# A change to a kernel

A Trainium2 kernel in raw Bass. Each change is traced through the code before it is run; then its result is given, and at the end why.

## The inputs

From the reference program:

~~~python
kernel_name = 'mk_pixart_seq_d1_seqx_r4_5fe24f'
~~~

The reference program's inputs, by name, type and shape:

~~~text
x: float32 [16, 256, 256]
cond_1024: float32 [16, 256]
ctx_1024: float32 [16, 256, 256]
L0_xcond_W_mod: float32 [256, 1536]
L0_xcond_b_mod: float32 [1536]
L0_xcond_W_qkv: float32 [256, 768]
L0_xcond_b_qkv: float32 [768]
L0_xcond_W_proj: float32 [256, 256]
L0_xcond_b_proj: float32 [256]
L0_xcond_W_qc: float32 [256, 256]
L0_xcond_b_qc: float32 [256]
L0_xcond_W_kvc: float32 [256, 512]
L0_xcond_b_kvc: float32 [512]
L0_xcond_W_cproj: float32 [256, 256]
L0_xcond_b_cproj: float32 [256]
L0_xcond_W_mlp1: float32 [256, 1024]
L0_xcond_b_mlp1: float32 [1024]
L0_xcond_W_mlp2: float32 [1024, 256]
L0_xcond_b_mlp2: float32 [256]
~~~

## The kernel

This version passes the check below. Parts that the changes do not touch are left out, as marked.

~~~python
import concourse.bass as bass
from concourse import mybir
from contextlib import ExitStack
fp32 = mybir.dt.float32
f32r = mybir.dt.float32r
ALU = mybir.AluOpType
ACT = mybir.ActivationFunctionType
AXIS = mybir.AxisListType
B, N, H, NH, MLP = 16, 256, 256, 16, 1024
HD = H // NH
CB = H // 128
NB = N // 128
FB = MLP // 128
PAIRS = NH // 2
EPS = 1e-6
SCALE = HD ** -0.5
HI, LO = 0, 1
PLAN = {
    "A": [("scan_x", 0, 0, 0), ("attend_y", -2, 0, 0),
          ("split_y1", -2, 0, 0),
          ("stats_c", -1, 0, 0),
          ("up0", -3, 0, 1), ("up1", -3, 0, 1),
          ("pv_x3", -1, 1, 1),
          ("max_y1", -2, 2, 2),
          ("norm_x1", -1, 2, 2),
          ("apply_c", -1, 3, 3),
          ("out_x", -1, 4, 4),
          ("stats_y", -1, 5, 5),
          ("T_c", -1, 5, 6),
          ("pv_y0", -2, 5, 6), ("up2", -3, 6, 7), ("up3", -3, 6, 7), ("apply_y", -1, 7, 7),
          ("split_x0", 0, 8, 8),
          ("k_y", -1, 8, 9), ("T_y", -1, 8, 9),
          ("pv_y1", -2, 9, 9), ("max_x0", 0, 9, 10),
          ("q_y", -1, 10, 11), ("v_x", 0, 12, 12),
          ("norm_y0", -2, 12, 13), ("pv_y2", -2, 13, 13)],
    "B": [("scan_y", -1, 0, 0), ("attend_x", 0, 0, 0),
          ("split_x1", 0, 0, 0),
          ("stats_x", 1, 0, 0),
          ("down0", -3, 0, 1),
          ("pv_y3", -2, 1, 1),
          ("max_x1", 0, 2, 2),
          ("norm_y1", -2, 2, 2), ("apply_x", 1, 3, 3),
          ("out_y", -2, 4, 4),
          ("stats_m", -2, 5, 5), ("pv_x0", 0, 5, 5),
          ("T_x", 1, 6, 6), ("apply_m", -2, 7, 7),
          ("k_x", 1, 8, 8), ("split_y0", -1, 8, 8),
          ("q_x", 1, 9, 9), ("T_m", -2, 9, 10),
          ("pv_x1", 0, 9, 9), ("max_y0", -1, 10, 11),
          ("v_y", -1, 11, 12),
          ("norm_x0", 0, 12, 13), ("pv_x2", 0, 13, 13), ("down1", -3, 14, 15)],
}
STAGES = [(name, shift) for section in "AB" for name, shift, _, _ in PLAN[section]]
RANK = {name: i for i, (name, _) in enumerate(STAGES)}
SHIFT = dict(STAGES)
FIRST, LAST = -1, B + 2
LOOP = (4, B - 1)
UPS = [f"up{u}" for u in range(FB // 2)]
ACT_USES = {n: 1 for n in ("T_y", "T_c", "q_y", "k_y", "T_x", "T_m", "q_x", "k_x", *UPS)}
BANK_USES = ACT_USES | {n: 1 for n in ("out_x", "max_x0", "max_x1", "v_x", "out_y", "max_y0", "max_y1", "v_y",
                                       "down0", "down1")}
SCANS = {"scan_x": NH, "scan_y": NH}
ATTENDS = {"attend_x": NH, "attend_y": NH}
GROUPS = {f"pv_{s}{g}": 1 for s in "xy" for g in range(4)}
HALVES = {f"norm_{s}{h}": 1 for s in "xy" for h in range(2)}
NORMS = {"stats_c": 1, "stats_y": 1, "stats_m": 1, "stats_x": 1}
LOADS = {"x": {"q_x": 12}, "y": {"q_y": 12}}
MAXIMA = {"split_x0": 1, "split_x1": 1, "split_y0": 1, "split_y1": 1}
ROWS = [{"max_x0": 2, "max_y0": 2}, {"max_x1": 2, "max_y1": 2}]
LINKS = {n: 1 for n in ("stats_c", "stats_y", "stats_x", "stats_m", "T_x", "T_m", *MAXIMA)}
def build(nc, x, cond, ctx_in, W_mod, b_mod, W_qkv, b_qkv, W_proj, b_proj, W_qc, b_qc, W_kvc, b_kvc,
          W_cproj, b_cproj, W_mlp1, b_mlp1, W_mlp2, b_mlp2, out):
    def before(per, t, stage):
        def at(step, clamp):
            total = 0
            for name, n in per.items():
                ran = step + SHIFT[name] + (1 if RANK[name] < RANK[stage] else 0)
                total += n * (min(max(ran, 0), B) if clamp else ran)
            return total
        if isinstance(t, int):
            return at(t, True)
        slope = at(1, False) - at(0, False)
        base = at(0, False)
        return t * slope + base if slope else base
    def bank_of(t, stage, use):
        return (before(BANK_USES, t if isinstance(t, int) else LOOP[0], stage) + use) % 2
    def wait(eng, sem, value):
        if not isinstance(value, int) or value > 0:
            eng.wait_ge(sem, value)
    def head_of(half, g, j):
        return (2 * (2 * half + g) + j // 2) + PAIRS * (j % 2)
    es = ExitStack()
    with es:
        def sb(name, shape, dt=fp32):
            return es.enter_context(nc.sbuf_tensor(name, shape, dt))
        def sem(name):
            return es.enter_context(nc.semaphore(name))
        def dram(name, shape, dt=fp32):
            return nc.dram_tensor(name, shape, dt, kind="Internal").ap()
        WT = sb("WT", [128, 2, 4 * 2048], f32r)
        def weight(start, blocks, cols):
            return [WT[:, part, start:start + blocks * cols].rearrange("p (c n) -> p c n", c=blocks)
                    for part in (HI, LO)]
        w_qkv = weight(0, CB, 3 * H)
        w_qc = weight(1536, CB, H)
        w_kvc = weight(2048, CB, 2 * H)
        w_proj = weight(3072, 2, H)
        w_cproj = weight(3584, 2, H)
        w_mlp1 = weight(4096, CB, MLP)
        w_mlp2 = weight(6144, FB, H)
        QS = {s: sb(f"QS_{s}", [128, PAIRS, N], f32r) for s in "xy"}
        KS = {s: sb(f"KS_{s}", [128, PAIRS, N], f32r) for s in "xy"}
        V = {s: sb(f"V_{s}", [128, NB, NH, 32]) for s in "xy"}
        P = sb("P", [128, 8, NB, N])
        SQ = sb("SQ", [128, 2, 2, N], f32r)
        SK = sb("SK", [128, 2, 2, N], f32r)
        xT_x = sb("xT_x", [128, 2, CB, N], f32r)
        xT_y = sb("xT_y", [128, 2, CB, N], f32r)
        xT_c = sb("xT_c", [128, 2, CB, N], f32r)
        xT_m = sb("xT_m", [128, 2, CB, N], f32r)
        HH = sb("HH", [128, 2, FB, N], f32r)
        HF = sb("HF", [128, 2, 2, N])
# ... lines 122 to 133 left out
        PT = sb("PT", [128, 2, 8, 32])
        PN = sb("PN", [128, 8, 2, HD])
        PO = sb("PO", [128, N])
        OT = sb("OT", [128, 2, 2, N], f32r)
        rsum = sb("rsum", [128, 2, 8])
        MX = sb("MX", [128, NB, 2, 2, PAIRS // 2])
        MH = sb("MH", [128, 2, NB, 2, 2, PAIRS // 2], f32r)
        MT = [sb(f"MT{i}", [NH, N], f32r) for i in range(2)]
# ... lines 142 to 169 left out
        scan_bank = [es.enter_context(nc.psum_tensor(f"scan{i}", [128, 512], fp32)) for i in range(2)]
        score_bank = [es.enter_context(nc.psum_tensor(f"score{i}", [128, 512], fp32)) for i in range(2)]
        pv_bank = [es.enter_context(nc.psum_tensor(f"pv{i}", [128, 512], fp32)) for i in range(2)]
        bank = [es.enter_context(nc.psum_tensor(f"bank{i}", [128, 512], fp32)) for i in range(2)]
# ... lines 174 to 201 left out
        s_exp = sem("s_exp")
        s_pv = sem("s_pv")
        s_pv_read = sem("s_pv_read")
        s_OT = sem("s_OT")
# ... lines 206 to 226 left out
            def turned(lo, hi):
                return (dst[:, lo:hi].rearrange("p (b d h) -> p b h d", d=HD, h=PAIRS // 2),
                        src[:, lo:hi].rearrange("p (b h d) -> p b h d", d=HD, h=PAIRS // 2))
            def plain(lo, hi):
                return dst[:, lo:hi], src[:, lo:hi]
# ... lines 232 to 238 left out
        def steps(eng, step):
            for t in range(FIRST, LOOP[0]):
                yield_step(step, t)
            with eng.Fori(LOOP[0], LOOP[1]) as t:
                step(t, lambda name: True)
            for t in range(LOOP[1], LAST + 1):
                yield_step(step, t)
        def yield_step(step, t):
            step(t, lambda name: 0 <= t + SHIFT[name] < B)
        def section(letter, t, has, slot, tasks, column=2):
            for s in range(NH):
                slot(s)
                for stage in PLAN[letter]:
                    name = stage[0]
                    if stage[column] == s and name in tasks and has(name):
                        tasks[name](t)
        MODC, QKVC, QCC, KVCC, MLPC = 0, 12, 18, 20, 24
        PARTS = ((HI, HI), (HI, LO), (LO, HI))
        @block.sync
        def _(sp):
# ... lines 259 to 270 left out
                sp.dma_start(dst[:, :], src.partition_broadcast(128)).then_inc(s_const, 16)
            def load_weights(i):
                if i < 2:
                    sp.wait_ge(s_mod, 2)
                else:
                    sp.wait_ge(s_weight_lo, i - 1)
                to = stage_w[:, (i % 2) * 2048:(i % 2 + 1) * 2048]
                if i == 0:
                    sp.dma_start(to[:, 0:1536].rearrange("p (c n) -> p c n", c=CB),
                                 W_qkv.rearrange("(c p) n -> p c n", p=128)).then_inc(s_weight[i], 16)
                    sp.dma_start(to[:, 1536:2048].rearrange("p (c n) -> p c n", c=CB),
                                 W_qc.rearrange("(c p) n -> p c n", p=128)).then_inc(s_weight[i], 16)
                elif i == 1:
                    sp.dma_start(to[:, 0:1024].rearrange("p (c n) -> p c n", c=CB),
                                 W_kvc.rearrange("(c p) n -> p c n", p=128)).then_inc(s_weight[i], 16)
                    for k, w in enumerate((W_proj, W_cproj)):
                        dst = to[:, 1024 + 512 * k:1536 + 512 * k].rearrange("p (c n) -> p c n", c=2)
                        for g in range(2):
                            for j in range(4):
                                row = 32 * j + HD * g
                                for half in range(2):
                                    head = head_of(half, g, j)
                                    sp.dma_start(dst[row:row + HD, half, :],
                                                 w[head * HD:(head + 1) * HD, :]).then_inc(s_weight[i], 16)
                elif i == 2:
                    sp.dma_start(to.rearrange("p (c n) -> p c n", c=CB),
                                 W_mlp1.rearrange("(c p) n -> p c n", p=128)).then_inc(s_weight[i], 16)
                else:
                    sp.dma_start(to.rearrange("p (c n) -> p c n", c=FB),
                                 W_mlp2.rearrange("(c p) n -> p c n", p=128)).then_inc(s_weight[i], 16)
            sp.wait_ge(s_modC, 1)
            sp.dma_start(d_mod.rearrange("b p k -> p b k"), mod_all[:, :, :]).then_inc(s_modD, 16)
            load_weights(0)
            sp.wait_ge(s_modC, 2)
            sp.dma_start(d_gate, gate_all).then_inc(s_modD, 16)
            sp.wait_ge(s_modD, 32)
            def stack(t, s, which, half):
                src, dst, parts = {"q": (SQ, QS[s], (HI, HI, LO)), "k": (SK, KS[s], (HI, LO, HI))}[which]
                if half == 0:
                    sp.wait_ge(s_bank_done, before(BANK_USES, t, f"{which}_{s}") + 1)
                for par in range(2):
                    for c, part in enumerate(parts):
                        row = 64 * par + HD * c
                        sp.dma_start(dst[row:row + HD, 4 * half:4 * half + 4, :].bitcast(fp32),
                                     src[64 * half:64 * half + 64, part, par, :].bitcast(fp32))\
                            .then_inc(s_load[s][half], 16)
            def second_halves(t, s, attend, has):
                wait(sp, s_score_full, before(ATTENDS, t, attend) + (NH if has(attend) else 0))
                stack(t, s, "k", 1)
                stack(t, s, "q", 1)
            def rows(t, s, half):
                sp.wait_ge(s_bank_done, before(BANK_USES, t, f"max_{s}{half}") + 1)
                for par in range(2):
                    row = 64 * par + 3 * HD
                    sp.dma_start(QS[s][row:row + 2, 4 * half:4 * half + 4, :].bitcast(fp32),
                                 MT[half][8 * par:8 * par + 8, :].bitcast(fp32)).then_inc(s_row[half], 16)
            def step(t, has):
                if has("down0"):
                    wait(sp, s_y, (t - 3) * 2)
                    sp.dma_start(gate_m[:, :], d_gate[t - 3, H:2 * H].partition_broadcast(128)).then_inc(s_gate_m, 16)
                if has("max_y1"):
                    rows(t, "y", 1)
                if has("T_m"):
                    sp.dma_start(mod_m[:, :], d_mod[t - 2, :, 4:8]).then_inc(s_modm, 16)
                if has("scan_x"):
                    wait(sp, s_x1, t)
                    sp.dma_start(gate_a[:, :], d_gate[t, 0:H].partition_broadcast(128)).then_inc(s_gate_a, 16)
                if has("scan_x"):
                    wait(sp, s_xn_c, t)
                    sp.dma_start(c_in[:, :, :], ctx_in[t].rearrange("(a p) c -> p a c", p=128)).then_inc(s_c, 16)
                if has("k_y"):
                    stack(t, "y", "k", 0)
                if has("max_x0"):
                    rows(t, "x", 0)
                if has("q_y"):
                    stack(t, "y", "q", 0)
                if has("stats_x"):
                    wait(sp, s_x_bias, t + 1)
                    sp.dma_start(x_in[:, :, :], x[t + 1].rearrange("(a p) c -> p a c", p=128)).then_inc(s_x, 16)
                    sp.dma_start(mod_x[:, :], d_mod[t + 1, :, 0:4]).then_inc(s_modx, 16)
                if isinstance(t, int) and t == FIRST:
                    load_weights(1)
                    load_weights(2)
                if has("q_y"):
                    second_halves(t, "y", "attend_y", has)
                if isinstance(t, int) and t == 0:
                    load_weights(3)
                if has("max_x1"):
                    rows(t, "x", 1)
                if has("k_x"):
                    stack(t, "x", "k", 0)
                    stack(t, "x", "q", 0)
                if has("max_y0"):
                    rows(t, "y", 0)
                if has("q_x"):
                    second_halves(t, "x", "attend_x", has)
                if has("down1"):
                    sp.wait_ge(s_y, (t - 3) * 2 + 2)
                    sp.dma_start(out[t - 3].rearrange("(a p) c -> p a c", p=128), y[:, :, :]).then_inc(s_out, 16)
            steps(sp, step)
            sp.wait_ge(s_out, 16 * B)
        @block.gpsimd
        def _(pool):
            nc.gpsimd.memset(ident[:, :], 0.0).then_inc(s_pool, 1)
            pool.wait_ge(s_pool, 1)
            nc.gpsimd.affine_select(out=ident[:, :], in_=ident[:, :], compare_op=ALU.not_equal, fill=1.0, base=0,
                                    pattern=[[-1, 128]], channel_multiplier=1).then_inc(s_ident, 1)
            nc.gpsimd.memset(V["x"][:, :, :, :], 1.0)
            nc.gpsimd.memset(V["y"][:, :, :, :], 1.0).then_inc(s_ident, 1)
            nc.gpsimd.memset(KS["x"][:, :, :].bitcast(fp32), 1.0)
            nc.gpsimd.memset(KS["y"][:, :, :].bitcast(fp32), 1.0).then_inc(s_ident, 1)
            nc.gpsimd.memset(eps[:, :], EPS)
            nc.gpsimd.memset(minus_half[:, :], -0.5).then_inc(s_ident, 1)
            pool.wait_ge(s_ident, 4)
            pool.wait_ge(s_const, 16 * 5)
            def deviation(t, stage, n):
                pool.wait_ge(s_mv, before(NORMS, t, stage) + 1)
                nc.gpsimd.tensor_tensor(var_eps[:, 0:n], mv[:, 0:n, 1], eps[:, 0:n], ALU.add).then_inc(s_eps, 1)
                pool.wait_ge(s_eps, before(NORMS, t, stage) + 1)
                nc.gpsimd.tensor_tensor(rstd[:, 0:n], var_eps[:, 0:n], minus_half[:, 0:n], ALU.pow).then_inc(s_rstd, 1)
            def hidden_low(t, u):
                pool.wait_ge(s_bank_done, before(BANK_USES, t, f"up{u}") + 1)
                nc.gpsimd.tensor_tensor(HH[:, LO, 2 * u:2 * u + 2, :], HF[:, u % 2, :, :],
                                        HH[:, HI, 2 * u:2 * u + 2, :].bitcast(fp32),
                                        ALU.subtract).then_inc(s_hidden_lo, 1)
            def step(t, has):
                if has("stats_c"):
                    deviation(t, "stats_c", 2)
                if has("up0"):
                    hidden_low(t, 0)
                    hidden_low(t, 1)
                if has("stats_y"):
                    deviation(t, "stats_y", 2)
                if has("up0"):
                    hidden_low(t, 2)
                    hidden_low(t, 3)
                if has("scan_x"):
                    pool.wait_ge(s_gate_a, t * 16 + 16)
                    nc.gpsimd.tensor_tensor(gb_a[:, :], gate_a[:, :], bc_proj[:, :], ALU.mult).then_inc(s_gb_a, 1)
                    pool.wait_ge(s_x, t * 16 + 16)
                    pool.wait_ge(s_gb_a, t + 1)
                    for a in range(NB):
                        last = nc.gpsimd.tensor_tensor(x_bias[:, a, :], x_in[:, a, :], gb_a[:, :], ALU.add)
                    last.then_inc(s_x_bias, 1)
                if has("up0"):
                    pool.wait_ge(s_gate_m, (t - 3) * 16 + 16)
                    nc.gpsimd.tensor_tensor(gb_m[:, :], gate_m[:, :], bc_mlp2[:, :], ALU.mult).then_inc(s_gb_m, 1)
                    pool.wait_ge(s_gb_m, t - 2)
                    for a in range(NB):
                        last = nc.gpsimd.tensor_tensor(x2_bias[:, a, :], x2[:, a, :], gb_m[:, :], ALU.add)
                    last.then_inc(s_x2_bias, 1)
                if has("stats_x"):
                    deviation(t, "stats_x", 2)
                if has("stats_m"):
                    deviation(t, "stats_m", 2)
                if has("stats_y"):
                    for a in range(NB):
                        last = nc.gpsimd.tensor_tensor(x1_bias[:, a, :], x1[:, a, :], bc_cproj[:, :], ALU.add)
                    last.then_inc(s_x1_bias, 1)
            steps(pool, step)
        @block.tensor
        def _(pe):
            pe.wait_ge(s_ident, 3)
            pe.wait_ge(s_small, 16 * 8)
            pe.wait_ge(s_bias_rows, 1)
            nc.tensor.transpose(scan_bank[0][:, 0:32], bias_rows, ident[0:32, 0:32])
            nc.tensor.transpose(scan_bank[0][:, 32:64], turned_rows, ident[0:32, 0:32])
            pe.wait_ge(s_silu, 1)
            for c in range(CB):
                last = nc.tensor.transpose(scan_bank[1][:, c * B:(c + 1) * B],
                                           cond_sb[:, 2, c * 128:(c + 1) * 128], ident[0:B, 0:B])
            last.then_inc(s_startT, 1)
            pe.wait_ge(s_startC, 1)
            pe.wait_ge(s_wmod, 16)
            wmod = P[:, :, :, :].rearrange("p a b c -> p (a b c)")[:, 0:CB * 6 * H].rearrange("p (c n) -> p c n", c=CB)
            for k, blk in enumerate((0, 1, 2, 3, 6, 7, 8, 9)):
                for c in range(CB):
                    last = nc.tensor.matmul(score_bank[0][:, k * B:(k + 1) * B], wmod[:, c, blk * 128:(blk + 1) * 128],
                                            silu_T[:, c, :], start=(c == 0), stop=(c == CB - 1))
            last.then_inc(s_mod, 1)
            for i in range(2):
                for c in range(CB):
                    last = nc.tensor.matmul(score_bank[1][0:B, i * H:(i + 1) * H], silu_T[:, c, :],
                                            wmod[:, c, (3 * i + 2) * H:(3 * i + 3) * H],
                                            start=(c == 0), stop=(c == CB - 1))
            last.then_inc(s_mod, 1)
            pe.wait_ge(s_modC, 2)
            def take(t, stage, use):
                wait(pe, s_bank_done, before(BANK_USES, t, stage) + use - 1)
                return bank[bank_of(t, stage, use)]
            def transposes(t, stage, use, src):
                to = take(t, stage, use)
                for c in range(CB):
                    for a in range(NB):
                        last = nc.tensor.transpose(to[:, c * N + a * 128:c * N + (a + 1) * 128],
                                                   src[:, a, c * 128:(c + 1) * 128], ident[:, :])
                last.then_inc(s_bank_full, 1)
            def columns(t, stage, use, w, xT, blocks):
                to = take(t, stage, use)
                for i, blk in enumerate(blocks):
                    n = 0
                    for c in range(CB):
                        for a, b in PARTS:
                            last = nc.tensor.matmul(to[:, i * N:(i + 1) * N], w[a][:, c, blk * 128:(blk + 1) * 128],
                                                    xT[:, b, c, :], start=(n == 0), stop=(n == 3 * CB - 1))
                            n += 1
                last.then_inc(s_bank_full, 1)
            def tokens(to, xT, w, c0, blocks, at, a):
                n = 0
                for c in range(blocks):
                    for i, j in PARTS:
                        last = nc.tensor.matmul(to[:, at:at + H], xT[:, i, c, a * 128:(a + 1) * 128],
                                                w[j][:, c, c0:c0 + H], start=(n == 0), stop=(n == 3 * blocks - 1))
                        n += 1
                return last
            def values(t, stage, w, c0, xT):
                to = take(t, stage, 0)
                for a in range(NB):
                    last = tokens(to, xT, w, c0, CB, a * H, a)
                last.then_inc(s_bank_full, 1)
            def maxima(t, stage, half):
                to = take(t, stage, 0)
                pe.wait_ge(s_max, before(MAXIMA, t, stage))
                for a in range(NB):
                    last = nc.tensor.transpose(to[0:NH, a * 128:(a + 1) * 128],
                                               MH[:, half, a, :, :, :].rearrange("p a b c -> p (a b c)").bitcast(fp32),
                                               ident[:, :])
                last.then_inc(s_bank_full, 1)
            def outputs(t, stage, w, attend):
                to = take(t, stage, 0)
                pe.wait_ge(s_OT, before(HALVES, t, f"norm_{attend}1") + 1)
                for a in range(NB):
                    last = tokens(to, OT, w, 0, 2, a * H, a)
                last.then_inc(s_bank_full, 1)
            def up(t, u):
                if u == 0:
                    pe.wait_ge(s_bank_done, before(BANK_USES, t - 1, "T_m") + 1)
                columns(t, f"up{u}", 0, w_mlp1, xT_m, (2 * u, 2 * u + 1))
            def down(t, a):
                if a == 0:
                    pe.wait_ge(s_hidden_lo, (t - 3) * 4 + 4)
                to = take(t, f"down{a}", 0)
                tokens(to, HH, w_mlp2, 0, FB, 0, a).then_inc(s_bank_full, 1)
            def transposed(t, stage, ready, count, src):
                pe.wait_ge(ready, count)
                transposes(t, stage, 0, src)
            def split_of(t, stage):
                pe.wait_ge(s_bank_done, before(BANK_USES, t, stage) + 1)
            def product(t, stage, after, w, xT, blocks):
                split_of(t, after)
                columns(t, stage, 0, w, xT, blocks)
            def weighted(t, s, grp):
                half, g = divmod(grp, 2)
                section_start = {"x3": "scan_x", "y3": "scan_y", "x": "scan_y", "y": "scan_x"}
                start = section_start[f"{s}3" if grp == 3 else s]
                pe.wait_ge(s_exp, before(ATTENDS, t, start) + (0 if grp == 3 else 4 * grp + 4))
                if g == 0:
                    later = t + 1 if (s, half) == ("x", 1) else t
                    wait(pe, s_pv_read, before(HALVES, later, f"norm_{s}{half}") - 1)
                for kb in range(NB):
                    for j in range(4):
                        last = nc.tensor.matmul(
                            pv_bank[half][32 * j:32 * j + 32, g * N:(g + 1) * N],
                            V[s][:, kb, head_of(half, g, j), :],
                            P[:, (4 * grp + j) % 8, kb, :], start=(kb == 0), stop=(kb == NB - 1))
                last.then_inc(s_pv, 1)
            tasks = {
                **{f"up{u}": lambda t, u=u: up(t, u) for u in range(FB // 2)},
                **{f"pv_{s}{g}": lambda t, s=s, g=g: weighted(t, s, g) for s in "xy" for g in range(4)},
                "v_x": lambda t: values(t, "v_x", w_qkv, 2 * H, xT_x),
                "v_y": lambda t: values(t, "v_y", w_kvc, H, xT_c),
                "out_x": lambda t: outputs(t, "out_x", w_proj, "x"),
                "T_y": lambda t: transposed(t, "T_y", s_xn_y, t, xn_a),
                "T_c": lambda t: transposed(t, "T_c", s_xn_c, t, xn_b),
                "q_y": lambda t: product(t, "q_y", "T_y", w_qc, xT_y, (0, 1)),
                "k_y": lambda t: product(t, "k_y", "T_c", w_kvc, xT_c, (0, 1)),
                "max_x0": lambda t: maxima(t, "max_x0", 0),
                "max_x1": lambda t: maxima(t, "max_x1", 1),
                "down0": lambda t: down(t, 0),
                "T_x": lambda t: transposed(t, "T_x", s_xn_x, t + 2, xn_b),
                "down1": lambda t: down(t, 1),
                "out_y": lambda t: outputs(t, "out_y", w_cproj, "y"),
                "T_m": lambda t: transposed(t, "T_m", s_xn_m, t - 1, xn_a),
                "q_x": lambda t: product(t, "q_x", "T_x", w_qkv, xT_x, (0, 1)),
                "k_x": lambda t: product(t, "k_x", "T_x", w_qkv, xT_x, (2, 3)),
                "max_y0": lambda t: maxima(t, "max_y0", 0),
                "max_y1": lambda t: maxima(t, "max_y1", 1),
            }
            def heads(letter, t, has, s1, s2):
                scan, attend = "scan_" + s1, "attend_" + s2
                scans = before(SCANS, t, scan)
                scores = before(ATTENDS, t, attend)
                def slot(s):
                    p, par = divmod(s, 2)
                    if has(scan):
                        if s % PAIRS == 0:
                            pe.wait_ge(s_load[s1][s // PAIRS], before(LOADS[s1], t, scan) * 16)
                        wait(pe, s_scan_done, scans + s - 1)
                        for a in range(NB):
                            last = nc.tensor.matmul(
# ... lines 571 to 573 left out
                        last.then_inc(s_scan_full, 1)
                    if has(attend):
                        if s % PAIRS == 0:
                            half = s // PAIRS
                            brought = before(ROWS[half], t, f"max_{s2}{half}") + 2 if half else \
                                before(ROWS[half], t, attend)
                            pe.wait_ge(s_row[half], brought * 16)
                        wait(pe, s_exp, scores + s - 1)
                        for kb in range(NB):
                            last = nc.tensor.matmul(
                                score_bank[s % 2][:, kb * N:(kb + 1) * N],
                                KS[s2][64 * par:64 * par + 3 * HD + 2, p, kb * 128:(kb + 1) * 128],
                                QS[s2][64 * par:64 * par + 3 * HD + 2, p, :], start=True, stop=True)
                        last.then_inc(s_score_full, 1)
                section(letter, t, has, slot, tasks)
            def step(t, has):
                if isinstance(t, int) and t == 1:
                    pe.wait_ge(s_weight_lo, 4)
                heads("A", t, has, "x", "y")
                if isinstance(t, int) and t == FIRST:
                    pe.wait_ge(s_weight_lo, 1)
                heads("B", t, has, "y", "x")
            steps(pe, step)
        @block.scalar
        def _(act):
            act.wait_ge(s_small, 16 * 8)
            nc.scalar.activation(cond_sb[:, 1, :], cond_sb[:, 0, :], ACT.Exp, scale=-1.0).then_inc(s_exp0, 1)
            def split_weights(i):
                act.wait_ge(s_weight[i], 16 * (2, 33, 1, 1)[i])
                for dst, src in weight_views(i, HI):
                    last = nc.scalar.activation(dst, src, ACT.Copy)
                last.then_inc(s_weight_hi, 1)
            split_weights(0)
            def full(t, stage, use=0):
                act.wait_ge(s_bank_full, before(BANK_USES, t, stage) + use + 1)
                return bank[bank_of(t, stage, use)]
            def copied(t, stage, dst):
                src = full(t, stage)
                nc.scalar.activation(dst[:, HI, :, :].rearrange("p c n -> p (c n)"), src[:, :],
                                     ACT.Copy).then_inc(s_bank_hi, 1)
            def modulated(t, stage, mod, loaded, count):
                act.wait_ge(loaded, count)
                src = full(t, stage)
                for c in range(CB):
                    last = nc.scalar.activation(xm[:, c, :], src[:, c * N:(c + 1) * N], ACT.Identity,
                                                bias=mod[:, c:c + 1], scale=mod[:, 2 + c:3 + c])
                last.then_inc(s_bank_hi, 1)
            def projected(t, stage, dst, col):
                if stage[0] == "k":
                    for s in "xy":
                        for half in range(2):
                            wait(act, s_load[s][half], before(LOADS[s], t, stage) * 16)
                src = full(t, stage)
                for i in range(2):
                    last = nc.scalar.activation(dst[:, HI, i, :], src[:, i * N:(i + 1) * N], ACT.Identity,
                                                bias=bias_cols[:, col + i:col + i + 1])
                last.then_inc(s_bank_hi, 1)
            def up(t, u):
                src = full(t, f"up{u}")
                wait(act, s_hidden_lo, (t - 3) * 4 + u - 1)
                for i in range(2):
                    col = MLPC + 2 * u + i
                    last = nc.scalar.activation(HF[:, u % 2, i, :], src[:, i * N:(i + 1) * N],
                                                ACT.Gelu_apprx_tanh, bias=bias_cols[:, col:col + 1])
                last.then_inc(s_bank_hi, 1)
            tasks = {
                **{f"up{u}": lambda t, u=u: up(t, u) for u in range(FB // 2)},
                "T_y": lambda t: copied(t, "T_y", xT_y),
                "T_c": lambda t: copied(t, "T_c", xT_c),
                "q_y": lambda t: projected(t, "q_y", SQ, 32 + QCC),
                "k_y": lambda t: projected(t, "k_y", SK, 32 + KVCC),
                "T_x": lambda t: modulated(t, "T_x", mod_x, s_modx, (t + 1) * 16 + 16),
                "T_m": lambda t: modulated(t, "T_m", mod_m, s_modm, (t - 2) * 16 + 16),
                "q_x": lambda t: projected(t, "q_x", SQ, 32 + QKVC),
                "k_x": lambda t: projected(t, "k_x", SK, 32 + QKVC + 2),
            }
            def heads(letter, t, has, attend):
                scores = before(ATTENDS, t, attend)
                def slot(s):
                    if has(attend):
                        act.wait_ge(s_score_full, scores + s + 1)
                        if s % 4 == 0:
                            wait(act, s_pv, before(GROUPS, t, attend) + s // 4)
                        nc.scalar.activation(P[:, s % 8, :, :].rearrange("p a n -> p (a n)"), score_bank[s % 2][:, :],
                                             ACT.Exp, scale=SCALE).then_inc(s_exp, 1)
                section(letter, t, has, slot, tasks)
            def step(t, has):
                if isinstance(t, int) and t == 0:
                    split_weights(1)
                heads("A", t, has, "attend_y")
                if isinstance(t, int) and t == 0:
                    split_weights(2)
                    split_weights(3)
                    act.wait_ge(s_weight_lo, 4)
                heads("B", t, has, "attend_x")
            steps(act, step)
        @block.vector
        def _(dve):
            nc.vector.memset(QS["x"][:, :, :].bitcast(fp32), 0.0)
            nc.vector.memset(QS["y"][:, :, :].bitcast(fp32), 0.0)
            dve.wait_ge(s_small, 16 * 8)
            nc.vector.tensor_copy(turned_rows.rearrange("p (b d h) -> p b h d", d=HD, h=PAIRS // 2),
                                  bias_rows.rearrange("p (b h d) -> p b h d", d=HD, h=PAIRS // 2))\
                .then_inc(s_bias_rows, 1)
            dve.wait_ge(s_exp0, 1)
            nc.vector.tensor_scalar_add(cond_sb[:, 2, :], cond_sb[:, 1, :], 1.0).then_inc(s_silu_part, 1)
            dve.wait_ge(s_silu_part, 1)
            nc.vector.reciprocal(cond_sb[:, 1, :], cond_sb[:, 2, :]).then_inc(s_silu_part, 1)
            dve.wait_ge(s_silu_part, 2)
            nc.vector.tensor_tensor(cond_sb[:, 2, :], cond_sb[:, 1, :], cond_sb[:, 0, :], ALU.mult).then_inc(s_silu, 1)
            dve.wait_ge(s_startT, 1)
            nc.vector.tensor_copy(bias_cols[:, :], scan_bank[0][:, 0:64])
            nc.vector.tensor_copy(silu_T[:, :, :].rearrange("p c b -> p (c b)"),
                                  scan_bank[1][:, 0:CB * B]).then_inc(s_startC, 1)
            dve.wait_ge(s_startC, 1)
            dve.wait_ge(s_mod, 1)
            for k, blk in enumerate((0, 1, 2, 3, 6, 7, 8, 9)):
                last = nc.vector.tensor_scalar(mod_all[:, :, k], score_bank[0][:, k * B:(k + 1) * B],
                                               bias_cols[:, blk:blk + 1], float(k % 4 // 2), ALU.add, ALU.add)
            last.then_inc(s_modC, 1)
            dve.wait_ge(s_mod, 2)
            dve.wait_ge(s_small, 16 * 8)
            nc.vector.tensor_tensor(gate_all, score_bank[1][0:B, :], gate_bias, ALU.add).then_inc(s_modC, 1)
            def split_weights(i):
                dve.wait_ge(s_weight_hi, i + 1)
                for (dst, src), (high, _) in zip(weight_views(i, LO), weight_views(i, HI)):
                    last = nc.vector.tensor_tensor(dst, src, high.bitcast(fp32), ALU.subtract)
                last.then_inc(s_weight_lo, 1)
            split_weights(0)
            dve.wait_ge(s_const, 16 * 5)
            dve.wait_ge(s_ident, 3)
            def link(t, stage, instruction):
                instruction.then_inc(s_link, 1)
                dve.wait_ge(s_link, before(LINKS, t, stage) + 1)
            def full(t, stage, use=0):
                dve.wait_ge(s_bank_full, before(BANK_USES, t, stage) + use + 1)
                return bank[bank_of(t, stage, use)]
            def hi_done(t, stage, use=0):
                dve.wait_ge(s_bank_hi, before(ACT_USES, t, stage) + use + 1)
            def stats_of(t, stage, inputs):
                k = 0
                for src in inputs:
                    for a in range(NB):
                        last = nc.vector.bn_stats(stats[:, k, :], src[:, a, :])
                        k += 1
                link(t, stage, last)
                nc.vector.memset(spare[:, :], 0.0)
                for i in range(k):
                    last = nc.vector.bn_aggr(mv[:, i, :], stats[:, i, :])
                last.then_inc(s_mv, 1)
            def apply(t, stage, pairs):
                dve.wait_ge(s_mv, before(NORMS, t, stage))
                dve.wait_ge(s_rstd, before(NORMS, t, stage))
                k = 0
                for src, dst, ready in pairs:
                    for a in range(NB):
                        last = nc.vector.tensor_scalar(dst[:, a, :], src[:, a, :], mv[:, k, 0:1], rstd[:, k:k + 1],
                                                       ALU.subtract, ALU.mult)
                        k += 1
                    last.then_inc(ready, 1)
            def split_modulated(t, stage, xT):
                hi_done(t, stage)
                link(t, stage, nc.vector.tensor_copy(xT[:, HI, :, :], xm[:, :, :]))
                nc.vector.tensor_tensor(xT[:, LO, :, :], xm[:, :, :], xT[:, HI, :, :].bitcast(fp32),
                                        ALU.subtract).then_inc(s_bank_done, 1)
            def split_copied(t, stage, xT):
                src = full(t, stage)
                hi_done(t, stage)
                nc.vector.tensor_tensor(xT[:, LO, :, :].rearrange("p c n -> p (c n)"), src[:, :],
                                        xT[:, HI, :, :].rearrange("p c n -> p (c n)").bitcast(fp32),
                                        ALU.subtract).then_inc(s_bank_done, 1)
            def projected(t, stage, dst, col):
                src = full(t, stage)
                hi_done(t, stage)
                for i in range(2):
                    last = nc.vector.scalar_tensor_tensor(
                        out=dst[:, LO, i, :], in0=src[:, i * N:(i + 1) * N], scalar=bias_cols[:, col + i:col + i + 1],
                        in1=dst[:, HI, i, :].bitcast(fp32), op0=ALU.add, op1=ALU.subtract)
                last.then_inc(s_bank_done, 1)
            def values(t, s):
                src = full(t, "v_" + s)
                for a in range(NB):
                    last = nc.vector.tensor_tensor(
                        V[s][:, a, :, 0:HD], src[:, a * H:(a + 1) * H].rearrange("p (h d) -> p h d", d=HD),
                        bc_v[s][:, :].rearrange("p (h d) -> p h d", d=HD), ALU.add)
                last.then_inc(s_bank_done, 1)
            def normalise(t, s, half):
                done = before(HALVES, t, f"norm_{s}{half}")
                def link_pv(n, instruction):
                    instruction.then_inc(s_link_pv, 1)
                    dve.wait_ge(s_link_pv, done * 4 + n)
                dve.wait_ge(s_pv, before(GROUPS, t, f"pv_{s}{2 * half + 1}") + 1)
                nc.vector.transpose(PT[:, :, :, :].rearrange("p a b c -> p (a b c)"), pv_bank[half][:, :])\
                    .then_inc(s_pv_read, 1)
# ... lines 768 to 775 left out
            def split_maxima(t, s, half):
                step = t - 1 if (s, half) == ("y", 1) else t
                dve.wait_ge(s_scan_done, before(SCANS, step, "scan_" + s) + PAIRS * (half + 1))
                src = MX[:, :, half, :, :]
                link(t, f"split_{s}{half}", nc.vector.tensor_copy(MH[:, half, :, :, HI, :], src))
                nc.vector.tensor_tensor(MH[:, half, :, :, LO, :], src, MH[:, half, :, :, HI, :].bitcast(fp32),
                                        ALU.subtract).then_inc(s_max, 1)
            def copy_maxima(t, s, half):
                stage = f"max_{s}{half}"
                src = full(t, stage)
                wait(dve, s_row[half], before(ROWS[half], t, stage) * 16)
                nc.vector.tensor_copy(MT[half][:, :], src[0:NH, 0:N]).then_inc(s_bank_done, 1)
            def out_x(t):
                src = full(t, "out_x")
                for a in range(NB):
                    last = nc.vector.tensor_tensor(gated[:, a, :], src[:, a * H:(a + 1) * H], gate_a[:, :], ALU.mult)
                last.then_inc(s_bank_done, 1)
                dve.wait_ge(s_bank_done, before(BANK_USES, t, "out_x") + 1)
                dve.wait_ge(s_x_bias, t)
                wait(dve, s_x1_bias, t - 1)
                nc.vector.tensor_tensor(x1[:, :, :], gated[:, :, :], x_bias[:, :, :], ALU.add).then_inc(s_x1, 1)
            def out_y(t):
                src = full(t, "out_y")
                dve.wait_ge(s_x1_bias, t - 1)
                wait(dve, s_x2_bias, t - 2)
                nc.vector.tensor_tensor(x2[:, :, :].rearrange("p a c -> p (a c)"), src[:, :],
                                        x1_bias[:, :, :].rearrange("p a c -> p (a c)"),
                                        ALU.add).then_inc(s_bank_done, 1)
            def up(t, u):
                hi_done(t, f"up{u}")
                nc.vector.tensor_copy(HH[:, HI, 2 * u:2 * u + 2, :], HF[:, u % 2, :, :]).then_inc(s_bank_done, 1)
            def down(t, a):
                if a == 0:
                    dve.wait_ge(s_x2_bias, t - 2)
                    wait(dve, s_out, (t - 3) * 16)
                src = full(t, f"down{a}")
                nc.vector.tensor_tensor(y[:, a, :], src[:, 0:H], gate_m[:, :], ALU.mult).then_inc(s_bank_done, 1)
                dve.wait_ge(s_bank_done, before(BANK_USES, t, f"down{a}") + 1)
                nc.vector.tensor_tensor(y[:, a, :], y[:, a, :], x2_bias[:, a, :], ALU.add).then_inc(s_y, 1)
            def stats_c(t):
                dve.wait_ge(s_c, t * 16)
                stats_of(t, "stats_c", (c_in,))
            def stats_y(t):
                dve.wait_ge(s_x1, t)
                stats_of(t, "stats_y", (x1,))
            def stats_x(t):
                dve.wait_ge(s_x, (t + 1) * 16 + 16)
                stats_of(t, "stats_x", (x_in,))
            def stats_m(t):
                dve.wait_ge(s_bank_done, before(BANK_USES, t, "out_y") + 1)
                stats_of(t, "stats_m", (x2,))
            tasks = {
                **{f"up{u}": lambda t, u=u: up(t, u) for u in range(FB // 2)},
                **{f"norm_{s}{half}": lambda t, s=s, half=half: normalise(t, s, half)
                   for s in "xy" for half in range(2)},
                "out_x": out_x,
                "stats_y": stats_y,
                "stats_c": stats_c,
                "apply_c": lambda t: apply(t, "apply_c", ((c_in, xn_b, s_xn_c),)),
                "apply_y": lambda t: apply(t, "apply_y", ((x1, xn_a, s_xn_y),)),
                "T_y": lambda t: split_copied(t, "T_y", xT_y),
                "T_c": lambda t: split_copied(t, "T_c", xT_c),
                "q_y": lambda t: projected(t, "q_y", SQ, 32 + QCC),
                "k_y": lambda t: projected(t, "k_y", SK, 32 + KVCC),
                "split_x0": lambda t: split_maxima(t, "x", 0),
                "max_x0": lambda t: copy_maxima(t, "x", 0),
                "v_y": lambda t: values(t, "y"),
                "split_x1": lambda t: split_maxima(t, "x", 1),
# ... lines 844 to 846 left out
                "down0": lambda t: down(t, 0),
                "T_x": lambda t: split_modulated(t, "T_x", xT_x),
                "down1": lambda t: down(t, 1),
                "out_y": out_y,
                "stats_m": stats_m,
                "apply_m": lambda t: apply(t, "apply_m", ((x2, xn_a, s_xn_m),)),
                "T_m": lambda t: split_modulated(t, "T_m", xT_m),
                "q_x": lambda t: projected(t, "q_x", SQ, 32 + QKVC),
                "k_x": lambda t: projected(t, "k_x", SK, 32 + QKVC + 2),
                "split_y0": lambda t: split_maxima(t, "y", 0),
                "max_y0": lambda t: copy_maxima(t, "y", 0),
                "v_x": lambda t: values(t, "x"),
                "split_y1": lambda t: split_maxima(t, "y", 1),
                "max_y1": lambda t: copy_maxima(t, "y", 1),
            }
            def heads(letter, t, has, scan):
                def slot(s):
                    if has(scan):
                        p, par = divmod(s, 2)
                        half, p = divmod(p, PAIRS // 2)
                        dve.wait_ge(s_scan_full, before(SCANS, t, scan) + s + 1)
                        nc.vector.tensor_reduce(MX[:, :, half, par, p], scan_bank[s % 2][:, :].rearrange("p (a n) -> p a n", a=NB),
                                                AXIS.X, ALU.max, negate=True).then_inc(s_scan_done, 1)
                section(letter, t, has, slot, tasks, column=3)
            def step(t, has):
                if isinstance(t, int) and t == 0:
                    split_weights(1)
                heads("A", t, has, "scan_x")
                if isinstance(t, int) and t == 0:
                    split_weights(2)
                    split_weights(3)
                heads("B", t, has, "scan_y")
            steps(dve, step)
_INS = ["x", "cond_1024", "ctx_1024"] + ["L0_xcond_" + n for n in (
    "W_mod", "b_mod", "W_qkv", "b_qkv", "W_proj", "b_proj", "W_qc", "b_qc", "W_kvc", "b_kvc",
    "W_cproj", "b_cproj", "W_mlp1", "b_mlp1", "W_mlp2", "b_mlp2")]
def kernel(**inputs):
# ... lines 884 to 888 left out
    for name in _INS:
        a = np.ascontiguousarray(inputs[name])
        arrays["in_" + name] = a
        args.append(nc.dram_tensor("in_" + name, a.shape, mybir.dt.from_np(a.dtype), kind="ExternalInput").ap())
    args.append(nc.dram_tensor("out_x", (B, N, H), fp32, kind="ExternalOutput").ap())
# ... lines 894 to 897 left out
~~~

## The check

Each version is built for the chip and then run in the instruction-level simulator with its race detector on. The run must end, and the outputs must be finite and agree with the reference within bounds. A version can fail by a data race, a semaphore race, a deadlock, NaN or inf, wrong values, a read of memory that it has not written, or a refusal by the build. The simulator fills memory that was never written with NaN and refuses most reads of bytes that still belong to an earlier tile.

## Change 1, to the kernel above

~~~diff
--- before.py
+++ after.py
@@ -25,14 +25,14 @@
           ("norm_x1", -1, 2, 2),
           ("apply_c", -1, 3, 3),
           ("out_x", -1, 4, 4),
-          ("stats_y", -1, 5, 5),
-          ("T_c", -1, 5, 6),
-          ("pv_y0", -2, 5, 6), ("up2", -3, 6, 7), ("up3", -3, 6, 7), ("apply_y", -1, 7, 7),
+          ("stats_y", -1, 4, 4),
+          ("T_c", -1, 5, 5),
+          ("pv_y0", -2, 5, 6), ("apply_y", -1, 6, 6), ("T_y", -1, 7, 8),
           ("split_x0", 0, 8, 8),
-          ("k_y", -1, 8, 9), ("T_y", -1, 8, 9),
-          ("pv_y1", -2, 9, 9), ("max_x0", 0, 9, 10),
-          ("q_y", -1, 10, 11), ("v_x", 0, 12, 12),
-          ("norm_y0", -2, 12, 13), ("pv_y2", -2, 13, 13)],
+          ("k_y", -1, 8, 9), ("q_y", -1, 9, 10), ("pv_y1", -2, 9, 10),
+          ("max_x0", 0, 10, 11),
+          ("up2", -3, 11, 12), ("up3", -3, 11, 12),
+          ("norm_y0", -2, 13, 13), ("pv_y2", -2, 13, 13), ("v_x", 0, 14, 15)],
     "B": [("scan_y", -1, 0, 0), ("attend_x", 0, 0, 0),
           ("split_x1", 0, 0, 0),
           ("stats_x", 1, 0, 0),
@@ -40,10 +40,10 @@
           ("pv_y3", -2, 1, 1),
           ("max_x1", 0, 2, 2),
           ("norm_y1", -2, 2, 2), ("apply_x", 1, 3, 3),
-          ("out_y", -2, 4, 4),
-          ("stats_m", -2, 5, 5), ("pv_x0", 0, 5, 5),
-          ("T_x", 1, 6, 6), ("apply_m", -2, 7, 7),
-          ("k_x", 1, 8, 8), ("split_y0", -1, 8, 8),
+          ("T_x", 1, 4, 5),
+          ("out_y", -2, 5, 6),
+          ("stats_m", -2, 6, 6), ("pv_x0", 0, 6, 6),
+          ("k_x", 1, 8, 8), ("apply_m", -2, 8, 8), ("split_y0", -1, 8, 8),
           ("q_x", 1, 9, 9), ("T_m", -2, 9, 10),
           ("pv_x1", 0, 9, 9), ("max_y0", -1, 10, 11),
           ("v_y", -1, 11, 12),
@@ -340,10 +340,10 @@
                     sp.dma_start(c_in[:, :, :], ctx_in[t].rearrange("(a p) c -> p a c", p=128)).then_inc(s_c, 16)
                 if has("k_y"):
                     stack(t, "y", "k", 0)
+                if has("q_y"):
+                    stack(t, "y", "q", 0)
                 if has("max_x0"):
                     rows(t, "x", 0)
-                if has("q_y"):
-                    stack(t, "y", "q", 0)
                 if has("stats_x"):
                     wait(sp, s_x_bias, t + 1)
                     sp.dma_start(x_in[:, :, :], x[t + 1].rearrange("(a p) c -> p a c", p=128)).then_inc(s_x, 16)
@@ -401,9 +401,6 @@
                     hidden_low(t, 1)
                 if has("stats_y"):
                     deviation(t, "stats_y", 2)
-                if has("up0"):
-                    hidden_low(t, 2)
-                    hidden_low(t, 3)
                 if has("scan_x"):
                     pool.wait_ge(s_gate_a, t * 16 + 16)
                     nc.gpsimd.tensor_tensor(gb_a[:, :], gate_a[:, :], bc_proj[:, :], ALU.mult).then_inc(s_gb_a, 1)
@@ -412,6 +409,9 @@
                     for a in range(NB):
                         last = nc.gpsimd.tensor_tensor(x_bias[:, a, :], x_in[:, a, :], gb_a[:, :], ALU.add)
                     last.then_inc(s_x_bias, 1)
+                if has("up0"):
+                    hidden_low(t, 2)
+                    hidden_low(t, 3)
                 if has("up0"):
                     pool.wait_ge(s_gate_m, (t - 3) * 16 + 16)
                     nc.gpsimd.tensor_tensor(gb_m[:, :], gate_m[:, :], bc_mlp2[:, :], ALU.mult).then_inc(s_gb_m, 1)
~~~

### Trace

1. Hunks in order, no judgement.
 - Hunk 1, `PLAN["A"]`: `stats_y` 5→4. `T_c` DVE slot 6→5. `apply_y` 7→6. `T_y` to (7,8), ahead of `k_y`. `q_y` to (9,10). `pv_y1` to (9,10). `max_x0` to (10,11). `up2/up3` from (6,7) to (11,12). `norm_y0` to (13,13). `v_x` from (12,12) to (14,15), last. Touches both `bank` tensors, s_bank_full/hi/done counts, HF, HH, xT_y, xn_a, V["x"].
 - Hunk 2, `PLAN["B"]`: `T_x` (4,5) ahead of `out_y` (5,6). `stats_m` and `pv_x0` at 6. `apply_m` at 8, after `k_x`. Touches xm, xT_x, x2, OT, mv.
 - Hunk 3, SP: the `q_y` stack goes ahead of the `max_x0` rows. Touches QS["y"], s_load, s_row.
 - Hunks 4 and 5, Pool: `hidden_low(t,2)` and `(t,3)` go from before the x_bias work to after it. Touches s_hidden_lo, HH LO.

2. Do RANK-based counts still match execution order? `section` runs slot by slot, and plan order within a slot. PE/ACT column in A: 0,0,0,0,0,0,1,2,2,3,4,4,5,5,6,7,8,8,9,9,10,11,11,13,13,14. DVE column: 0,0,0,0,1,1,1,2,2,3,4,4,5,6,6,8,8,9,10,10,11,12,12,13,13,15. Both never fall. In B the PE column ends ...3,4,5,6,6,8,8,8,9,9,9,10,11,12,13,14. The DVE column falls only at `pv_x1` (9 after `T_m` 10), a PE-only task. Every `before` therefore still counts in execution order. There are 22 bank uses per step, an even number, so `bank_of` with LOOP[0] holds for each Fori trip.

3. Deadlock through `take`? It waits for the use two back. PE slot against the DVE slot it needs, A: T_c 5 needs max_y1 2; T_y 7 needs out_x 4; k_y 8 needs T_c 5; q_y 9 needs T_y 8; max_x0 10 needs k_y 9; up2 11 needs q_y 10; up3 11 needs max_x0 11; v_x 14 needs up2 12. The tight one is up3. `slot(s)` is called before the tasks, so PE has issued scan 11 and DVE can reach its slot 11 copy. That copy needs the PE transpose of slot 10 and earlier `s_row` increments only. In B: down0 0 needs up3; max_x1 2 needs v_x at A 15; T_x 4 needs down0 1; out_y 5 needs max_x1 2; k_x 8 needs T_x 5; q_x 9 needs out_y 6; T_m 9 needs k_x 8; max_y0 10 needs q_x 9; v_y 11 needs T_m 10. None points forward.

4. Producer waits for transposes. `T_y` waits `s_xn_y, t`; apply_y at DVE slot 6 makes it t, and PE asks at 7. Its rstd needs Pool `deviation(t,"stats_y")`, which still follows only hidden 0 and 1, fed by up0/up1 at DVE slot 1. `T_x` waits t+2 at slot 4, and apply_x runs at 3. `T_m` asks at 9, and apply_m runs at 8. These close.

5. Does moving Pool's hidden_low starve anyone? Pool in step t: x_bias waits `s_gate_a`, whose DMA waits `s_x1, t` (out_x, slot 4). Then hidden 2 and 3 wait DVE slot 12. ACT up2 waits (t-3)*4+1 and up3 waits +2, both given by hidden 0 and 1. At t=4 these are 5 and 6; four came from step 3 and two from the early pair. PE down0 waits 8, met after up3. DVE down0 waits `s_x2_bias, t-2`, produced right after, with nothing of DVE section B needed. If hidden had stayed before x_bias, SP's `s_x_bias` wait would merely be later. No cycle.

6. HF and HH reuse. up2 on ACT overwrites HF[0] after hidden 0, which itself followed the DVE copy of up0. The next up0 waits (t-3)*4-1, i.e. hidden 2 of the previous step. xT_m is read by up2/up3 at PE 11 and rewritten at DVE B 10, after DVE passed up3. Ordered.

7. V["x"]: does `pv_x0` see the v_x values, now written at DVE A 15? `weighted` prints no wait on v_x. PE reaches pv_x0 at B slot 6, after take(max_x1), take(T_x) and take(out_y). In a middle trip take(max_x1) waits through v_x. At t=0, down0 and out_y are absent; T_x is the second use after v_x, so its take waits for v_x. At t=15, T_x is absent, but down0 and max_x1 run, and max_x1's take covers it. The overwritten V was last read by pv_x3 at PE A 1, before v_x filled its bank; DVE waits `s_bank_full`. Both directions close.

8. xT_x: `T_x` writes batch t+1 in B while v_x at PE A 14 reads batch t. DVE v_x at A 15 waited on that product, so DVE's T_x at B 5 is later. Ordered despite the shift.

9. xm: ACT writes it for T_x and again for T_m. PE's take for T_m covers uses through k_x, hence T_x's DVE split; ACT then waits the bank fill. xn_b alternates apply_c, T_c, apply_x, T_x; xn_a alternates apply_y, T_y, apply_m, T_m. DVE passes each transpose's split before rewriting.

10. DVE same-engine reads after writes. out_x then stats_y now share slot 4: `dve.wait_ge(s_x1, t)` stands between them. out_y then stats_m share slot 6: stats_m waits `before(BANK_USES, t, "out_y") + 1`. LINKS order in B is split_x1, stats_x, T_x, stats_m, split_y0, T_m, identical to DVE order. mv is rewritten by stats_y after apply_c, which waited s_rstd, so Pool's read is over.

11. Pool's final x1_bias write against out_y's read: Pool has waited s_mv for stats_m, which still follows out_y on DVE. At t=1 neither exists. At t=17 stats_y is absent, so nothing is written.

12. SP: k_y, q_y, max_x0 is now the bank order. The q stack half 0 overwrites QS["y"] pairs 0–3, read by attend_y slots 0–7; q_y is issued at PE slot 9 and waited through DVE. The Trainium skill's TensorE page says matmuls start and complete in program order. k_y is at slot 8, also past. SQ/SK reuse: ACT `projected` for k_y waits all earlier s_load and q_y follows it. The total of 12 DMAs per half is unchanged, waited in full. max_x0's rows come before B slot 0, where attend_x waits `s_row[0]`.

13. P and the pv banks. ACT exp 8 in B waits pv_x0, now PE 6, still ahead of slot 8; PE slot 7 needs only exp 6. pv_x0 needs `s_pv_read` through norm_y0, DVE A 13. pv_y1 at PE 9 precedes ACT slot 12 and norm_y0 13. OT: norm_x0 at B 13 follows out_y's product, consumed by DVE at 6. Part of `normalise` is left out; no verdict is built on it, and its printed counts follow RANK.

14. Start-up: at t=-1 section B has T_x, k_x, q_x in unchanged relative order, behind `s_weight_lo, 1`. v_x at t=0 uses w_qkv only, already split. No access pattern or operand is new.

15. Weighing: no fault found. The riskiest access is pv_x0's read of the later-written V["x"], closed by `wait(pe, s_bank_done, before(BANK_USES, t, stage) + use - 1)` in the takes of max_x1 or T_x. The forecast is a pass, with the left-out lines as the remaining doubt.

Verdict before the run: it passes the check (chance of passing: 89 in 100).

### Result

The version deadlocked.

~~~text
DeadlockException: Deadlock detected!
simulate(): machine quiescent with 48 timeline(s) still parked — deadlock:
  core 0 I-1082: parked on SemWait { wait: SyncWait { sync_type: semaphore, id: 131, ant_name: Some("s_exp"), wait_mode: sem_ge_imm, wait_value: Some(5), wait_reg: None }, receive_overhead_ns: 29 }
  core 0 I-152: parked on SemWait { wait: SyncWait { sync_type: semaphore, id: 127, ant_name: Some("s_bank_done"), wait_mode: sem_ge_imm, wait_value: Some(8), wait_reg: None }, receive_overhead_ns: 0 }
  core 0 I-4365: parked on SemWait { wait: SyncWait { sync_type: semaphore, id: 132, ant_name: Some("s_pv"), wait_mode: sem_ge_imm, wait_value: Some(1), wait_reg: None }, receive_overhead_ns: 8 }
[cut]
~~~

## Trying a fix

At t = 0 no group has run, so `before(GROUPS, t, attend)` is 0 in section B, and with `pv_y3` absent ACT at slot 4 waits for `s_pv` 1, which only `pv_x0` can give. PE slot 6 first waits for `s_exp` 5 through `scores + s - 1`, the exponential ACT is withholding. The change moved `pv_x0` from slot 5 to 6, behind that wait; step 13 counted only steady trips. Likely SP's `s_bank_done` 8 is the stack for `k_x` waiting behind them. The printed message is cut. `pv_x0` must issue after four exponentials and before PE asks for five: PE slot 5. The ACT wait can stay. At t = 17 the absent `pv_x3` makes `pv_y0` equally strict, but it kept slot 5; the group-1 products at slot 9 also fit.

~~~diff
--- before.py
+++ after.py
@@ -43,5 +43,5 @@
           ("T_x", 1, 4, 5),
           ("out_y", -2, 5, 6),
-          ("stats_m", -2, 6, 6), ("pv_x0", 0, 6, 6),
+          ("stats_m", -2, 6, 6), ("pv_x0", 0, 5, 6),
           ("k_x", 1, 8, 8), ("apply_m", -2, 8, 8), ("split_y0", -1, 8, 8),
           ("q_x", 1, 9, 9), ("T_m", -2, 9, 10),
~~~

PE slot 5 asks for `s_exp` 4 and then issues `pv_x0`, which raises `s_pv` to 1 and frees ACT at slot 4. Plan order is kept, so all ranks and counts stand, and `pv_x0` still follows the takes of `max_x1`, `T_x` and `out_y` that order V["x"]. `out_y` shares the slot ahead of it but is absent at t = 0 and 1. A second fault in the reshuffled plan, hidden so far, is the remaining risk. Chance of passing: 88 in 100.

The patched version passed the check.

The run confirms that moving `pv_x0` back to PE slot 5 cures the deadlock; the patched version was not run on a chip. No wait is added and no check loosened. Given up is only the later PE slot of `pv_x0`; every other move of change 1 stays, though no run tested one alone. The ACT wait is still one group too strict at `t=0`, 1 and 17, and could be mended there by counting the groups that precede `pv_x0` or `pv_y0` by name, as in `before(GROUPS, t, "pv_x0") + s // 4 - 1`.

## Why change 1 failed

A cumulative count names no group: when an earlier one does not run, the next must pay for it. `wait(act, s_pv, before(GROUPS, t, attend) + s // 4)` is such a count. `section` calls `slot(s)` before the slot's tasks, so whatever a product needs to be issued includes the PE waits of its own slot.

Before the change, the row `("pv_x0", 0, 5, 5)` protected these lines: slot 5 asks for no more exponentials than `pv_x0` itself does.

By the code, the cycle lies in the semaphore values, so a chip would hang too. The Trainium skill's page on debugging hangs lists unsatisfiable semaphore waits as a cause.

The trace in hindsight. Step 13 failed. It wrote "ACT exp 8 in B waits pv_x0, now PE 6, still ahead of slot 8", which holds only where `pv_y3` pays for slot 4. `has` drops `pv_y3` at `t=0` and also at `t=1`. There the later ACT waits move on by one group: exp 4 needs `pv_x0`, exp 8 needs `pv_x1`, exp 12 needs `pv_x2`. `pv_x1` at 9 and `pv_x2` at 13 still fit.

Step 14 looked at start-up but stopped at `T_x`, `k_x`, `q_x` and `v_x`, never running `attend_x` at `t=0`. Step 3 tested for deadlock only through `take`, leaving out the s_exp and s_pv loop. The printed code gave every number needed, and the patched version changes one of them.

To carry over. When a software-pipelined task moves to a later slot, recompute at the first and last steps every cumulative wait that its increment feeds, with the absent tasks taken out, and compare it with every wait that the task's engine makes before it issues the task, those of the new slot included.
